# A change to a kernel

A Trainium2 kernel in raw Bass for eight cores. Each change is traced through the code before it is run; then its result is given, and at the end why.

## The inputs

From the reference program:

~~~python
kernel_name = 'mk_sandwich_d1_jaxref_2048_db4f90'
def setup_inputs(seed: int = 0):
    np.random.seed(seed)
    _w = jnp.asarray
    def _L0_attn_setup():
        import jax, jax.numpy as jnp
        import numpy as np
        N_HEADS = 32
        N_KV_HEADS = 8
        ROPE_THETA = 10000.0
        def _rope(x):
            B, S, H, D = x.shape
            inv_freq = 1.0 / ROPE_THETA ** (jnp.arange(0, D, 2, dtype=jnp.float32) / D)
            ang = jnp.arange(S, dtype=jnp.float32)[:, None] * inv_freq[None, :]
            cos = jnp.cos(ang)[None, :, None, :].astype(x.dtype)
            sin = jnp.sin(ang)[None, :, None, :].astype(x.dtype)
            x1 = x[..., 0::2]
            x2 = x[..., 1::2]
            r1 = x1 * cos - x2 * sin
            r2 = x1 * sin + x2 * cos
            return jnp.stack([r1, r2], axis=-1).reshape(B, S, H, D)
        key = jax.random.key(seed)
        ks = jax.random.split(key, 5)
        dim, kv_dim = (2048, 512)
        B, S = (2, 1024)
        s = 0.02
        return {'x': jax.random.normal(ks[0], (B, S, dim), dtype=jnp.float32), 'wq': jax.random.normal(ks[1], (dim, dim), dtype=jnp.float32) * s, 'wk': jax.random.normal(ks[2], (dim, kv_dim), dtype=jnp.float32) * s, 'wv': jax.random.normal(ks[3], (dim, kv_dim), dtype=jnp.float32) * s, 'wo': jax.random.normal(ks[4], (dim, dim), dtype=jnp.float32) * s}
    _L0_attn_in = _L0_attn_setup()
    def _L0_ffn_setup():
        import jax, jax.numpy as jnp
        import numpy as np
        @jax.custom_vjp
        def ste_sign(x):
            return jnp.sign(x)
        def _ste_fwd(x):
            return (jnp.sign(x), None)
        def _ste_bwd(_, g):
            return (g,)
        ste_sign.defvjp(_ste_fwd, _ste_bwd)
        D_MODEL = 2048
        D_HIDDEN = 8192
        key = jax.random.key(seed)
        k_x, k_up, k_dn = jax.random.split(key, 3)
        x = jax.random.normal(k_x, (2, 2048, D_MODEL), dtype=jnp.float32)
        up_weight = jax.random.normal(k_up, (D_HIDDEN, D_MODEL), dtype=jnp.float32) * 0.02
        down_weight = jax.random.normal(k_dn, (D_MODEL, D_HIDDEN), dtype=jnp.float32) * 0.02
        up_scale = jnp.ones((D_HIDDEN,), dtype=jnp.float32)
        down_scale = jnp.ones((D_MODEL,), dtype=jnp.float32)
        output_scale = jnp.ones((1,), dtype=jnp.float32)
        return {'x': x, 'up_weight': up_weight, 'down_weight': down_weight, 'up_scale': up_scale, 'down_scale': down_scale, 'output_scale': output_scale}
    _L0_ffn_in = _L0_ffn_setup()
    _d = {
        "L0_attn_x": _L0_attn_in["x"],
        "L0_attn_wq": _L0_attn_in["wq"],
        "L0_attn_wk": _L0_attn_in["wk"],
        "L0_attn_wv": _L0_attn_in["wv"],
        "L0_attn_wo": _L0_attn_in["wo"],
        "L0_ffn_up_weight": _L0_ffn_in["up_weight"],
        "L0_ffn_down_weight": _L0_ffn_in["down_weight"],
        "L0_ffn_up_scale": _L0_ffn_in["up_scale"],
        "L0_ffn_down_scale": _L0_ffn_in["down_scale"],
        "L0_ffn_output_scale": _L0_ffn_in["output_scale"],
    }
    _x0 = _d["L0_attn_x"]
    _d["L0_attn_x"] = jax.random.normal(jax.random.fold_in(jax.random.key(seed), 1), (2, 4096, 2048), dtype=_x0.dtype)
    del _x0
    return _d
~~~

## The kernel

This version passes the check below. Parts that the changes do not touch are left out, as marked.

~~~python
import numpy as np
from contextlib import ExitStack
import concourse.bass as bass
import concourse.mybir as mybir
from concourse.bass_utils import run_bass_kernel_spmd
F32 = mybir.dt.float32
BF16 = mybir.dt.bfloat16
AF = mybir.ActivationFunctionType
ALU = mybir.AluOpType
ENGINES = ("sync", "gpsimd", "tensor", "vector", "scalar")
KB = 1024
NT = 32
class Prog:
# ... lines 14 to 21 left out
    def sem(self, name):
        self.sems[name] = self.stack.enter_context(self.nc.semaphore(name))
        self.cnt[name] = 0
    def do(self, eng, fn, sig=None, inc=1):
# ... lines 26 to 31 left out
    def wait(self, eng, *toks):
        for tok in toks:
            if tok is None:
                continue
            sig, val = tok
            if val <= 0 or self.seen[eng].get(sig, 0) >= val:
                continue
            self.seen[eng][sig] = val
            self.buf[eng].append(("wait", sig, val))
    def now(self, sig):
        return (sig, self.cnt[sig])
    def v(self, fn):
        return self.do("vector", fn, "v")
    def s(self, fn):
        return self.do("scalar", fn, "s")
    def mm(self, out, lhsT, rhs, start, stop, sig=False):
        return self.do("tensor", lambda e: e.matmul(out, lhsT, rhs, start=start, stop=stop),
                       "t" if sig else None)
    def tr(self, out, in_, ident, sig=False):
        return self.do("tensor", lambda e: e.transpose(out, in_, ident), "t" if sig else None)
    def dma(self, eng, out, in_, sig):
        return self.do(eng, lambda e: e.dma_start(out=out, in_=in_), sig, 16)
    def flush(self):
        for eng in ENGINES:
# ... lines 56 to 68 left out
            {"sync": self.block.sync, "gpsimd": self.block.gpsimd, "tensor": self.block.tensor,
             "vector": self.block.vector, "scalar": self.block.scalar}[eng](body)
def build_nc():
# ... lines 72 to 79 stand in the diff
    ups = nc.dram_tensor("ups", [128, 64], F32, kind="ExternalInput")
    dns = nc.dram_tensor("dns", [1, 2048], F32, kind="ExternalInput")
    outsc = nc.dram_tensor("outsc", [1, 1], F32, kind="ExternalInput")
    csn = nc.dram_tensor("csn", [4096, 96], F32, kind="ExternalInput")
# ... lines 84 to 89 stand in the diff
    stack = ExitStack()
    with stack, nc.Block() as block:
        p = Prog(nc, block, stack)
# ... lines 93 to 99 stand in the diff
        epsb = at("epsb", 0.5, 1, F32)
        ebias = at("ebias", 0.5625, 1, F32)
        outs_sb = at("outs_sb", 0.625, 1, F32)
# ... lines 103 to 143 stand in the diff
        hid = [at("hida", Z + 48, 16 * 512, BF16), at("hidb", Z + 80, 16 * 512, BF16)]
        dacc = at("dacc", Z + 112, 8 * 2048, F32)
        sf_sb = at("sf_sb", Z + 176, 2048, F32)
        xr_lo = [at(f"xr_lo{i}", Z + kb, 2048, F32) for i, kb in enumerate((32, 40, 96, 104))]
        bst8 = at("bst8", 1.0625, 8 * 24, F32)
# ... lines 149 to 163 stand in the diff
            if t >= NT:
# ... lines 165 to 189 stand in the diff
        def ln_scalars(b, t_st):
            p.wait("vector", *t_st)
# ... lines 192 to 204 left out
        def front(t):
            if t >= NT:
                return
            b = t % 2
            p.wait("vector", t_x[t], bst_free[b])
            t_st = [p.v(lambda e, k=k: e.bn_stats(bst[b][:, k * 6:k * 6 + 6],
                                                  xb[b][:, k * 512:(k + 1) * 512])) for k in range(4)]
            ln_scalars(b, t_st)
            p.wait("scalar", t_x[t], xn_free[b])
            t_xn[t] = p.s(lambda e: e.activation(xn[b][:], xb[b][:], AF.Identity,
                                                 bias=mv[b][:, 4:5], scale=mv[b][:, 3:4]))
            bst_free[b] = t_xn[t]
# ... lines 217 to 223 stand in the diff
            b = t % 2
            own = t < 8
            toks = []
            for h in range(2):
                p.wait("tensor", t_xn[t], tp_free[h], t_id)
                t_tp = None
                for j in range(8):
                    ic = h * 8 + j
                    t_tp = p.tr(tpP[h][:, j * 128:(j + 1) * 128], xn[b][:, ic * 128:(ic + 1) * 128],
                                id_bf[:], sig=(j == 7))
                xn_free[b] = t_tp
# ... lines 235 to 393 stand in the diff
        ps2 = stack.enter_context(ExitStack())
        sc = [ps2.enter_context(nc.psum_tensor(f"sc{i}", [128, 1024], F32)) for i in range(3)]
# ... lines 396 to 402 stand in the diff
        t_pv = [None] * NS
        pv_free = [None]
        qt_used = {}
        now = [0]
        vec = [0.0]
        def s_mm(s):
            if s >= NS:
                return
            hf, pi, qs, k2 = steps[s]
            pp, j = pi // 4, pi % 4
            if k2 == 0 and qs == 0 and j == 0:
                for t in range(4 * hf, 4 * hf + 4):
# ... lines 415 to 421 stand in the diff
                    t_s[s] = p.mm(sc[s % 3][:, r * 512 + c * 256:r * 512 + c * 256 + 256],
                                  KT[64 * r:64 * r + 64, k0:k0 + 128],
                                  q_[64 * r:64 * r + 64, j * 512 + qs * 256:j * 512 + qs * 256 + 256],
                                  True, True, sig=(c == 1 and r == 1))
            qt_used[hf, pp] = t_s[s]
        def s_exp(s):
            if s >= NS:
                return
            p.wait("scalar", t_s[s], t_eb, t_pv[s - NE] if s >= NE else None)
            t_e[s] = p.s(lambda e: e.activation(ex[s % NE][:], sc[s % 3][:], AF.Exp,
                                                bias=ebias[:], scale=0.125))
        def s_pv(s):
            hf, pi, qs, k2 = steps[s]
            pp = pi // 4
            p.wait("tensor", t_e[s], t_ones, t_ones2)
            if k2 == 0:
# ... lines 438 to 444 stand in the diff
                        pv[:, r * 256:(r + 1) * 256], VT[:, o:o + 128],
# ... lines 446 to 449 left out
        t_ao = {}
        def s_norm(s):
            hf, pi, qs, k2 = steps[s]
# ... lines 453 to 470 stand in the diff
        def until(at_):
            while now[0] < at_ + 0.7:
                yield
        f_free = [None]
        t_wl = {}
        def load_blk(buf, dst, src, row, waits):
            t_wl[buf] = []
            for k in range(4):
                p.wait("gpsimd", *(waits[k] if waits else ()))
# ... lines 480 to 485 stand in the diff
            for ic in range(16):
# ... lines 487 to 519 stand in the diff
        xF_free = [None]
        yF_free = [None, None]
        bF_free = [None, None]
        xn2F_free = [None]
        t_x2T = [None] * 8
        t_n = [None] * 4
        def o_acc(t, q, grab):
# ... lines 527 to 529 left out
            p.wait("tensor", f_free[0])
            tk = None
            for ic in range(16):
                p.wait("tensor", t_wl["wf"][ic // 4], t_ao[0, ic])
                tk = p.mm(fP[:], aoT[0][:, ic * 512 + t * 128: ic * 512 + t * 128 + 128],
# ... lines 535 to 541 stand in the diff
            p.v(lambda e: e.tensor_copy(yF[b][:, q * 512:(q + 1) * 512], fP[:]))
            f_free[0] = p.v(lambda e: e.bn_stats(bst[b][:, q * 6:q * 6 + 6], fP[:]))
            yield from until(vec_busy(1.45))
        def o_scalars(b):
            p.wait("vector", p.now("v"))
# ... lines 547 to 554 left out
        def o_norm(t):
# ... lines 556 to 562 stand in the diff
            t_y = p.v(lambda e: e.tensor_scalar(y[:], y[:], mv[b][:, 3:4], mv[b][:, 4:5], ALU.mult, ALU.add))
            vec_busy(1.4)
# ... lines 565 to 580 left out
            vec_busy(2.8)
# ... lines 582 to 588 stand in the diff
            yield from until(vec_busy(1.5))
            t_n[t] = t_
        def o_turn(t):
            if t_n[t] is None or t_x2T[t] is not None:
                return
            for h in range(2):
                p.wait("tensor", t_n[t], f_free[0])
                t_tp = None
# ... lines 597 to 604 stand in the diff
                    bass.AP(xn2T[0], h * 8 * 512 + t * 128, [[16 * 512, 128], [512, 8], [1, 128]]),
# ... lines 606 to 623 stand in the diff
            load_panels(2, "wp2", [wo_free[0][3][0]])
            for t in (2, 3):
                while t_x2T[t] is None:
# ... lines 627 to 636 stand in the diff
            p.wait("gpsimd", *waits)
            for k in range(4):
                t_wp[q] = p.dma("gpsimd", wo_q[q][:, k * 2048:(k + 1) * 2048],
                                wo[q * 128:(q + 1) * 128, k * 2048:(k + 1) * 2048], sig)
# ... lines 641 to 643 left out
        fill = fills()
        for s in range(3):
            s_mm(s)
        s_exp(0)
# ... lines 648 to 653 stand in the diff
            s_exp(g + 3)
# ... lines 655 to 657 left out
                s_norm(g + 1)
# ... lines 659 to 665 stand in the diff
        ps3 = stack.enter_context(ExitStack())
# ... lines 667 to 669 left out
        t_xn2 = [None] * 8
# ... lines 671 to 679 left out
        def stage_w(n, k, sl, eng="sync"):
            src, row = (upw, (n // 8) * 4 + n % 8) if n % 8 < 4 else (dnw, (n // 8) * 4 + n % 8 - 4)
            p.wait(eng, stg_free[sl])
# ... lines 683 to 698 left out
        def wo_mm(t):
# ... lines 700 to 703 left out
            def one(q, ic):
                p.wait("tensor", *(t_wl["wf"] if q == 0 else [t_wp[q]]))
                p.wait("tensor", t_ao[1, ic])
# ... lines 707 to 721 left out
        def wo_ln(t):
# ... lines 723 to 747 left out
            p.wait("sync", t_xn2[t])
        def wo_turn(t):
            b = t % 2
            wT = woP[b].ap().bitcast(BF16)
            p.wait("tensor", t_xn2[t])
            for h in range(2):
# ... lines 754 to 760 left out
                p.wait("vector", t_tp)
# ... lines 762 to 766 left out
        p.wait("scalar", *att)
# ... lines 768 to 775 stand in the diff
        sign_w(0, 0, 0)
# ... lines 777 to 792 left out
        o_done = t_w[7][3]
# ... lines 794 to 797 left out
        t_da = {}
# ... lines 799 to 805 stand in the diff
        def up(n, hcl, s_):
            U = (n // 8) % 2
            hc = (n % 8) * 4 + hcl
            a = hc % 2
            tk = None
            p.wait("tensor", acc_free[U, a * 2 + s_])
            for ic in range(16):
                p.wait("tensor", t_sign[n, ic // 4])
                tk = p.mm(half[U][:, a * 1024 + s_ * 512: a * 1024 + (s_ + 1) * 512],
# ... lines 815 to 818 left out
            p.wait("vector", tk, t_ups, hid_free[s_])
# ... lines 820 to 824 left out
        def down(n, gr, i, j, bank=None):
# ... lines 826 to 828 left out
            if j == 0:
                p.wait("tensor", acc_free[hb, ib])
# ... lines 831 to 884 left out
        p.wait("tensor", *t_x2T[0:4])
# ... lines 886 to 888 left out
        p.wait("sync", t_x2T[7])
# ... lines 890 to 894 left out
        p.wait("tensor", *t_x2T[4:8])
# ... lines 896 to 899 left out
        for qt in range(4):
            U = qt % 2
# ... lines 902 to 953 left out
        p.wait("sync", p.now("so"))
# ... lines 955 to 958 left out
    for pp in range(4):
# ... lines 960 to 966 left out
    csn = np.zeros((4096, 96), np.float32)
# ... lines 968 to 971 left out
def make_in_maps(L0_attn_x, L0_attn_wq, L0_attn_wk, L0_attn_wv, L0_attn_wo,
# ... lines 973 to 975 left out
    def rows(w):
        return np.ascontiguousarray(np.asarray(w).reshape(16, 128, 512).transpose(1, 0, 2)).reshape(128, 8192)
    wq_h = np.asarray(L0_attn_wq).reshape(2048, 32, 64)[:, heads].reshape(16, 128, 4, 512)
# ... lines 979 to 985 stand in the diff
        np.asarray(L0_ffn_down_weight).reshape(4, 512, 4, 16, 128).transpose(2, 0, 4, 3, 1)).reshape(2048, 8192)
    ups = np.ascontiguousarray(np.asarray(L0_ffn_up_scale).reshape(64, 128).T)
    in_maps = []
    for c in range(8):
# ... lines 990 to 996 stand in the diff
            "csn": _tables(qc),
# ... lines 998 to 1009 left out
~~~

## The check

Each version is built for the chip and then run in the instruction-level simulator with its race detector on. The run must end, and the outputs must be finite and agree with the reference within bounds. A version can fail by a data race, a semaphore race, a deadlock, NaN or inf, wrong values, a read of memory that it has not written, or a refusal by the build. The simulator fills memory that was never written with NaN and refuses most reads of bytes that still belong to an earlier tile. The race detector takes semaphore waits and drains, with what follows from them, as order. Queue order serves between TensorE's matmuls and transposes, except in the row-tile case below; on another engine it does not order a compute instruction's write after an earlier compute instruction's read, whatever the distance. It also counts as data races, when nothing orders them, two engines on one PSUM bank and 32-partition quadrant, reads included; two matmuls from different row tiles of one tiling mode into one bank and quadrant; and two Pool instructions in which different Q7 cores both read or both write the same 16 partitions, the cores being counted from each operand's start partition. A wait on an engine's compute instruction covers its earlier compute instructions. Most reads of SBUF or PSUM bytes last written under another tensor's name are refused, padding included.

## Change 1, to the kernel above

~~~diff
--- before.py
+++ after.py
@@ -72,8 +72,7 @@
     nc = bass.Bass("TRN2", target_bir_lowering=False)
     x = nc.dram_tensor("x", [4096, 2048], F32, kind="ExternalInput")
     wq = nc.dram_tensor("wq", [4 * 128, 8192], F32, kind="ExternalInput")
-    wk = nc.dram_tensor("wk", [128, 8192], F32, kind="ExternalInput")
-    wv = nc.dram_tensor("wv", [128, 8192], F32, kind="ExternalInput")
+    wkv = nc.dram_tensor("wkv", [2 * 128, 8192], F32, kind="ExternalInput")
     wo = nc.dram_tensor("wo", [4 * 128, 8192], F32, kind="ExternalInput")
     upw = nc.dram_tensor("upw", [2048, 8192], F32, kind="ExternalInput")
     dnw = nc.dram_tensor("dnw", [2048, 8192], F32, kind="ExternalInput")
@@ -84,6 +83,7 @@
     ident = nc.dram_tensor("ident", [128, 128], F32, kind="ExternalInput")
     out = nc.dram_tensor("out", [1024, 2048], F32, kind="ExternalOutput")
     xr2sp = nc.dram_tensor("xr2sp", [1024, 2048], F32, kind="Internal")
+    xsp = nc.dram_tensor("xsp", [24 * 128, 2048], BF16, kind="Internal")
     base = ((nc.sbuf_base + 63) // 64) * 64
     def at(name, kb, cols, dt, parts=128):
         return nc.alloc_sbuf_tensor_at(name, [parts, cols], dt, offset=base + int(kb * KB))
@@ -93,7 +93,7 @@
         for s in ("t", "v", "s", "x0", "x1", "cs0", "cs1", "cs2", "cs3", "cso", "c0", "c1", "g", "idl", "wql",
                   "wa0", "wa1", "wa2", "wa3", "wb0", "wb1", "wb2", "wb3", "wf0", "wf1", "wf2", "wf3",
                   "wp1", "wp2", "wp3", "sg0", "sg1", "sg2", "sg3",
-                  "xr0", "xr1", "xr2", "xr3", "sp0", "sp1", "sp2", "so"):
+                  "xr0", "xr1", "xr2", "xr3", "sp0", "sp1", "sp2", "so", "xs0", "xs1", "xs2", "rl0", "rl1"):
             p.sem(s)
         id_bf = at("id_bf", 0, 128, BF16)
         ups_sb = at("ups_sb", 0.25, 64, F32)
@@ -103,41 +103,43 @@
         bst = [at(f"bst{i}", 0.6875 + 0.125 * i, 24, F32) for i in range(2)]
         mv = [at(f"mv{i}", 0.9375 + 0.0625 * i, 8, F32) for i in range(2)]
         cs_own = at("cs_own", 1.0625, 8 * 96, F32)
-        kqF = at("kqF", 4.0625, 512, BF16)
-        Z = 5.125
+        Z = 4.125
         KT = at("KT", Z, 4 * 4096, BF16)
-        VT = at("VT", Z + 32, 32 * 768, BF16)
+        VT = at("VT", Z + 32, 4 * 32 * 192, BF16)
         xnT_own = at("xnT_own", Z + 80, 16 * 1024, BF16)
         aoT = [at(f"aoT{i}", Z + 128 + 16 * i, 16 * 512, BF16) for i in range(2)]
-        QTa = [at(f"QTa{i}", Z + 160 + 4 * i, 4 * 512, BF16) for i in range(2)]
-        QTb = [at(f"QTb{i}", Z + 168 + 4 * i, 4 * 512, BF16) for i in range(4)]
-        wstg = [at(f"wstg{i}", Z + 48 + 8 * i, 2048, F32) for i in range(4)]
-        wq0_sb = at("wq0_sb", Z + 64, 16 * 512, BF16)
-        wk_sb = at("wk_sb", Z + 112, 16 * 512, BF16)
-        wv_sb = at("wv_sb", Z + 128, 16 * 512, BF16)
-        xb = [at(f"xb{i}", Z + 144 + 8 * i, 2048, F32) for i in range(2)]
-        xn = [at(f"xn{i}", Z + 172 + 4 * i, 2048, BF16) for i in range(2)]
-        xnT_rg = [at(f"xnT_rg{i}", Z + 180 + 4 * i, 2048, BF16) for i in range(2)]
-        rpS = [at(f"rpS{i}", Z + 188 + 2 * i, 512, F32) for i in range(2)]
-        kqS = [at(f"kqS{i}", Z + 192 + i, 512, BF16) for i in range(4)]
-        cs_rg = [at(f"cs_rg{i}", Z + 196 + 0.375 * i, 96, F32) for i in range(4)]
+        QT = [[at(f"QT{h}{i}", Z + 160 + 8 * h + 4 * i, 4 * 512, BF16) for i in range(2)] for h in range(2)]
+        wstg = [at(f"wstg{i}", Z + kb, 2048, F32) for i, kb in enumerate((56, 64, 72, 184))]
+        wkv0 = at("wkv0", Z + 112, 16 * 512, BF16)
+        wq0 = [at(f"wq0_{i}", Z + 128 + 16 * i, 16 * 512, BF16) for i in range(2)]
+        xb = [at(f"xb{i}", Z + 16 + 8 * i, 2048, F32) for i in range(2)]
+        xn = [at(f"xn{i}", Z + 176 + 4 * i, 2048, BF16) for i in range(2)]
+        xnT_rg = [at(f"xnT_rg{i}", Z + 56 + 4 * i, 2048, BF16) for i in range(3)]
+        rpS = [at(f"rpS{i}", Z + 192 + 2 * i, 512, F32) for i in range(2)]
+        kS = [at(f"kS{i}", Z + 196 + 0.5 * i, 256, BF16) for i in range(2)]
+        qS = [at(f"qS{i}", Z + 197 + i, 512, BF16) for i in range(2)]
+        cs_rg = [at(f"cs_rg{i}", Z + 199 + 0.375 * i, 96, F32) for i in range(4)]
         wqA = at("wqA", Z + 112, 16 * 512, BF16)
-        wqB = at("wqB", Z + 144, 16 * 512, BF16)
+        W2 = at("W2", Z + 176, 16 * 512, BF16)
+        xnT_rl = [at(f"xnT_rl{i}", Z + 136 + 4 * i, 2048, BF16) for i in range(2)]
+        rpF = [at(f"rpF{i}", Z + 152 + 2 * i, 512, F32) for i in range(2)]
+        kqF = at("kqF", Z + 156, 512, BF16)
+        kF = at("kF", Z + 157, 256, BF16)
+        cs_f = [at(f"cs_f{i}", Z + 158 + 0.375 * i, 96, F32) for i in range(2)]
         NE = 4
-        ex = [at(f"ex{i}", Z + 184 + 2 * i, 1024, BF16) for i in range(NE)]
-        nsA = at("nsA", Z + 192, 512, F32)
-        den = at("den", Z + 196, 256, F32)
-        rpF = [at(f"rpF{i}", Z + 198 + 2 * i, 512, F32) for i in range(2)]
+        ex = [at(f"ex{i}", Z + 192 + 2 * i, 1024, BF16) for i in range(NE)]
+        nsA = at("nsA", Z + 200, 512, F32)
+        den = at("den", Z + 202, 256, F32)
         wo0 = at("wo0", Z + 80, 16 * 512, BF16)
         xn2T = [at("xn2Ta", Z + 96, 16 * 512, BF16), at("xn2Tb", Z + 32, 16 * 512, BF16)]
         yF = [at(f"yF{i}", Z + 112 + 8 * i, 2048, F32) for i in range(2)]
-        xresF = at("xresF", 1.0625, 1024, F32)
-        xn2F = at("xn2F", Z + 198, 2048, BF16)
+        xn2F = at("xn2F", Z + 160, 2048, BF16)
+        xresF = at("xresF", Z + 164, 1024, F32)
         wo_q = [wo0, at("wo1", Z + 112, 16 * 512, BF16), at("wo2", Z + 128, 16 * 512, BF16),
-                at("wo3", Z + 160, 16 * 512, BF16)]
+                at("wo3", Z + 176, 16 * 512, BF16)]
         yb = [at(f"yb{i}", Z + 8 * i, 2048, F32) for i in range(2)]
-        xres = [at(f"xres{i}", Z + 184 + 8 * i, 2048, F32) for i in range(2)]
-        xn2 = [at(f"xn2_{i}", Z + 176 + 4 * i, 2048, BF16) for i in range(2)]
+        xres = [at("xres0", Z + 160, 2048, F32), at("xres1", Z + 192, 2048, F32)]
+        xn2 = [at(f"xn2_{i}", Z + 168 + 4 * i, 2048, BF16) for i in range(2)]
         pan = [at("pan0", Z + 16, 16 * 512, BF16), at("pan1", Z, 16 * 512, BF16)]
         stg_kb = [64, 72, 184, 192]
         stg = [at(f"stg{i}", Z + stg_kb[i], 2048, F32) for i in range(4)]
@@ -149,15 +151,15 @@
         mv8 = at("mv8", 2.0, 8 * 8, F32)
         ps0 = stack.enter_context(ExitStack())
         tpP = [ps0.enter_context(nc.psum_tensor(f"tpP{i}", [128, 1024], BF16)) for i in range(2)]
-        kP = [ps0.enter_context(nc.psum_tensor(f"kP{i}", [128, 512], F32)) for i in range(2)]
-        vP = [ps0.enter_context(nc.psum_tensor(f"vP{i}", [128, 512], F32)) for i in range(2)]
-        qP = ps0.enter_context(nc.psum_tensor("qP", [128, 512], F32))
+        kvP = [ps0.enter_context(nc.psum_tensor(f"kvP{i}", [128, 512], F32)) for i in range(2)]
+        qP = [ps0.enter_context(nc.psum_tensor(f"qP{i}", [128, 512], F32)) for i in range(2)]
         ktP = ps0.enter_context(nc.psum_tensor("ktP", [128, 512], BF16))
+        qtP = ps0.enter_context(nc.psum_tensor("qtP", [128, 512], BF16))
         t_eb = p.v(lambda e: e.memset(ebias[:], -20.0))
         t_eps = p.v(lambda e: e.memset(epsb[:], 1e-5))
         t_id = p.dma("gpsimd", id_bf[:], ident[:], "idl")
         t_ones = p.do("gpsimd", lambda e: e.memset(
-            bass.AP(VT, 64, [[32 * 768, 128], [192, 40], [1, 64]]), 1.0), "g")
+            bass.AP(VT, 64, [[32 * 768, 128], [192, 64], [1, 64]]), 1.0), "g")
         t_x = [None] * NT
         xb_free = [None, None]
         def load_x(t):
@@ -165,25 +167,21 @@
                 return
             p.wait("sync", xb_free[t % 2])
             t_x[t] = p.dma("sync", xb[t % 2][:], x[t * 128:(t + 1) * 128, :], "x%d" % (t % 2))
-        stg_use = [None] * 4
-        def load_w(src, k):
-            p.wait("sync", stg_use[k])
-            return p.dma("sync", wstg[k][:], src[:, k * 2048:(k + 1) * 2048], "sg%d" % k)
-        def cast_w(dst, k, t_l):
-            eng = "vector" if k % 2 == 0 else "scalar"
+        def load_w(k):
+            return p.dma("sync", wstg[k][:], wkv[0:128, k * 2048:(k + 1) * 2048], "sg%d" % k)
+        def cast_w(k, t_l, eng):
             p.wait(eng, t_l)
-            if k % 2 == 0:
-                tok = p.v(lambda e: e.tensor_copy(dst[:, k * 2048:(k + 1) * 2048], wstg[k][:]))
-            else:
-                tok = p.s(lambda e: e.copy(dst[:, k * 2048:(k + 1) * 2048], wstg[k][:]))
-            stg_use[k] = tok
-            return tok
+            d = wkv0[:, k * 2048:(k + 1) * 2048]
+            if eng == "scalar":
+                return p.s(lambda e: e.copy(d, wstg[k][:]))
+            return p.v(lambda e: e.tensor_copy(d, wstg[k][:]))
         load_x(0)
         t_cso = p.dma("scalar", cs_own[:].rearrange("p (t c) -> p t c", c=96),
                       csn.ap()[0:1024, :].rearrange("(t p) c -> p t c", p=128), "cso")
         t_ups = p.dma("scalar", ups_sb[:], ups[:], "c0")
-        l_wk = [load_w(wk, k) for k in range(4)]
+        l_w = [load_w(k) for k in range(2)]
         load_x(1)
+        l_w += [load_w(k) for k in range(2, 4)]
         bst_free = [None, None]
         t_xn = [None] * NT
         xn_free = [None, None]
@@ -217,7 +215,8 @@
             xb_free[b] = t_xn[t]
         tp_free = [None, None]
         t_ev = [None] * NT
-        rg_free = [None, None]
+        rg_free = [None] * 3
+        t_xs = [None] * NT
         def turn(t):
             if t >= NT:
                 return
@@ -235,159 +234,149 @@
                 if own:
                     dst = bass.AP(xnT_own, h * 8 * 1024 + t * 128, [[16 * 1024, 128], [1024, 8], [1, 128]])
                 else:
-                    dst = xnT_rg[b][:, h * 1024:(h + 1) * 1024].rearrange("p (i c) -> p i c", c=128)
-                p.wait("scalar", t_tp, None if own else rg_free[b])
+                    dst = xnT_rg[t % 3][:, h * 1024:(h + 1) * 1024].rearrange("p (i c) -> p i c", c=128)
+                p.wait("scalar", t_tp)
+                if not own:
+                    p.wait("scalar", rg_free[t % 3], t_xs[t - 3], *t_w0)
                 tp_free[h] = p.s(lambda e, h=h, dst=dst: e.copy(
                     dst, tpP[h][:].rearrange("p (i c) -> p i c", c=128)))
                 toks.append(tp_free[h])
             t_ev[t] = toks
+        def spill(t):
+            if 8 <= t < NT:
+                p.wait("sync", *t_ev[t])
+                t_xs[t] = p.dma("sync", xsp[(t - 8) * 128:(t - 7) * 128, :], xnT_rg[t % 3][:], "xs%d" % (t % 3))
         cs_free = [None] * 4
         rp_free = [None]
-        kq_free = [None] * 4
-        kqF_free = [None]
-        def rope(src, cs, cso, dst, dst_free, rp, t_src, t_cs):
+        def rope(src, n, cs, cso, dst, dst_free, rp, t_src, t_cs):
             row = cs.shape[1]
-            cosA = bass.AP(cs, cso, [[row, 128], [0, 8], [1, 32], [0, 2]])
-            sinA = bass.AP(cs, cso + 32, [[row, 128], [0, 8], [2, 32], [1, 2]])
-            swap = bass.AP(src, 1, [[512, 128], [64, 8], [2, 32], [-1, 2]])
+            h = n // 64
+            cosA = bass.AP(cs, cso, [[row, 128], [0, h], [1, 32], [0, 2]])
+            sinA = bass.AP(cs, cso + 32, [[row, 128], [0, h], [2, 32], [1, 2]])
+            col = src[1]
+            swap = bass.AP(src[0], col + 1, [[512, 128], [64, h], [2, 32], [-1, 2]])
             p.wait("vector", t_src, t_cs, rp_free[0])
-            p.v(lambda e: e.tensor_tensor(rp[0][:].rearrange("p (h f q) -> p h f q", h=8, q=2),
-                                          src[:].rearrange("p (h f q) -> p h f q", h=8, q=2), cosA, ALU.mult))
-            t_b = p.v(lambda e: e.tensor_tensor(rp[1][:].rearrange("p (h f q) -> p h f q", h=8, q=2),
+            p.v(lambda e: e.tensor_tensor(rp[0][:, 0:n].rearrange("p (h f q) -> p h f q", h=h, q=2),
+                                          src[0][:, col:col + n].rearrange("p (h f q) -> p h f q", h=h, q=2),
+                                          cosA, ALU.mult))
+            t_b = p.v(lambda e: e.tensor_tensor(rp[1][:, 0:n].rearrange("p (h f q) -> p h f q", h=h, q=2),
                                                 swap, sinA, ALU.mult))
             p.wait("vector", t_b, dst_free)
-            rp_free[0] = p.v(lambda e: e.tensor_add(dst[:], rp[0][:], rp[1][:]))
+            rp_free[0] = p.v(lambda e: e.tensor_add(dst[:, 0:n], rp[0][:, 0:n], rp[1][:, 0:n]))
             return t_b, rp_free[0]
-        t_k = [None] * NT
-        t_v = [None] * NT
+        def flip(src, n, dst, t_src, pool, pool_free):
+            p.wait("tensor", t_src, pool_free)
+            t_f = None
+            for j in range(n // 128):
+                t_f = p.tr(pool[:, j * 128:(j + 1) * 128], src[:, j * 128:(j + 1) * 128], id_bf[:],
+                           sig=(j == n // 128 - 1))
+            p.wait("vector", t_f)
+            return t_f, p.v(lambda e: e.tensor_copy(dst, pool[:, 0:n].rearrange("p (j c) -> p j c", c=128)))
+        def kt_dst(blk, t):
+            return bass.AP(KT, blk * 8192 + t * 128, [[4 * 4096, 128], [4096, 2], [1, 128]])
+        def vt_dst(blk, t):
+            return bass.AP(VT, blk * 12288 + t * 192, [[32 * 768, 128], [6144, 2], [128, 2], [1, 64]])
+        def qt_dst(b, t):
+            return bass.AP(QT[t // 4][b % 2], (t % 4) * 128, [[4 * 512, 128], [512, 4], [1, 128]])
+        t_kv = [None] * NT
         t_rk = [None] * NT
-        k_free = [None, None]
-        v_free = [None, None]
+        kv_free = [[None, None], [None, None]]
+        kS_free = [None, None]
         kt_free = [None]
         t_csr = [None] * NT
+        t_kt = [None, None]
+        t_vt = [None, None]
         def xnT_of(t, ic):
             if t < 8:
                 return xnT_own[:, ic * 1024 + t * 128: ic * 1024 + t * 128 + 128]
-            return xnT_rg[t % 2][:, ic * 128:(ic + 1) * 128]
-        def k_mm(t):
+            return xnT_rg[t % 3][:, ic * 128:(ic + 1) * 128]
+        def kv_mm(t):
             b = t % 2
-            p.wait("tensor", k_free[b])
+            p.wait("tensor", *kv_free[b])
             for ic in range(16):
-                p.wait("tensor", t_ev[t][ic // 8], t_wk[ic // 4])
-                t_k[t] = p.mm(kP[b][:], xnT_of(t, ic), wk_sb[:, ic * 512:(ic + 1) * 512],
-                              ic == 0, ic == 15, sig=(ic == 15))
-        def v_mm(t):
+                p.wait("tensor", t_ev[t][ic // 8], t_w0[ic // 4])
+                t_kv[t] = p.mm(kvP[b][:], xnT_of(t, ic), wkv0[:, ic * 512:(ic + 1) * 512],
+                               ic == 0, ic == 15, sig=(ic == 15))
+            rg_free[t % 3] = t_kv[t]
+        def kv_out(t):
             b = t % 2
-            p.wait("tensor", v_free[b])
-            for ic in range(16):
-                p.wait("tensor", t_wv[ic // 4])
-                t_v[t] = p.mm(vP[b][:], xnT_of(t, ic), wv_sb[:, ic * 512:(ic + 1) * 512],
-                              ic == 0, ic == 15, sig=(ic == 15))
-            rg_free[b] = t_v[t]
-        def v_ev(t):
-            b = t % 2
-            p.wait("scalar", t_v[t])
-            if t >= 10:
-                p.wait("scalar", *stg_use)
-            if t >= 21:
-                p.wait("scalar", t_q0[7])
-            v_free[b] = p.s(lambda e: e.copy(
-                bass.AP(VT, t * 768, [[32 * 768, 128], [192, 4], [128, 2], [1, 64]]),
-                vP[b][:].rearrange("p (g a c) -> p g a c", g=4, a=2)))
-        def k_rope(t):
             if t < 8:
-                t_b, t_rk[t] = rope(kP[t % 2], cs_own, t * 96, kqS[t % 2], kq_free[t % 2], rpS, t_k[t], t_cso)
+                t_b, t_rk[t] = rope((kvP[b], 0), 256, cs_own, t * 96, kS[b], kS_free[b], rpS, t_kv[t], t_cso)
             else:
-                t_b, t_rk[t] = rope(kP[t % 2], cs_rg[t % 4], 0, kqS[t % 2], kq_free[t % 2], rpS, t_k[t], t_csr[t])
+                t_b, t_rk[t] = rope((kvP[b], 0), 256, cs_rg[t % 4], 0, kS[b], kS_free[b], rpS, t_kv[t], t_csr[t])
                 cs_free[t % 4] = t_b
-            k_free[t % 2] = t_b
+            t_vt[0] = p.v(lambda e: e.tensor_copy(
+                vt_dst(0, t), kvP[b][:, 256:512].rearrange("p (g a c) -> p g a c", g=2, a=2)))
+            kv_free[b] = [t_b, t_vt[0]]
         def load_cs(t):
             if t < 8 or t >= NT:
                 return
             p.wait("sync", cs_free[t % 4])
             t_csr[t] = p.dma("sync", cs_rg[t % 4][:], csn[t * 128:(t + 1) * 128, :], "cs%d" % (t % 4))
-        def flip(src, dst_aps, t_src, pool, pool_free):
-            p.wait("tensor", t_src, pool_free)
-            t_f = None
-            for j in range(4):
-                t_f = p.tr(pool[:, j * 128:(j + 1) * 128], src[:, j * 128:(j + 1) * 128], id_bf[:], sig=(j == 3))
-            p.wait("vector", t_f)
-            return t_f, p.v(lambda e: e.tensor_copy(
-                dst_aps, pool[:, 0:512].rearrange("p (j c) -> p j c", c=128)))
         def k_flip(t):
-            kq_free[t % 2], kt_free[0] = flip(
-                kqS[t % 2], bass.AP(KT, t * 128, [[4 * 4096, 128], [4096, 4], [1, 128]]), t_rk[t], ktP, kt_free[0])
-        t_q0 = [None] * 8
-        t_rq0 = [None] * 8
-        q_free = [None]
+            kS_free[t % 2], kt_free[0] = flip(kS[t % 2], 256, kt_dst(0, t), t_rk[t], ktP, kt_free[0])
+            t_kt[0] = kt_free[0]
+        t_q0 = [None] * 16
+        t_rq0 = [None] * 16
+        q_free = [None, None]
+        qS_free = [None, None]
+        qt_free = [None]
         t_qt = {}
-        def qt_dst(b, t):
-            q_ = QTa[b % 2] if t < 4 else QTb[b]
-            return bass.AP(q_, (t % 4) * 128, [[4 * 512, 128], [512, 4], [1, 128]])
-        def q0_mm(t):
-            p.wait("tensor", t_wq0, q_free[0])
+        def q0_mm(i):
+            b, t = i // 8, i % 8
+            p.wait("tensor", t_wq0[b], q_free[i % 2])
             for ic in range(16):
-                t_q0[t] = p.mm(qP[:], xnT_own[:, ic * 1024 + t * 128: ic * 1024 + t * 128 + 128],
-                               wq0_sb[:, ic * 512:(ic + 1) * 512], ic == 0, ic == 15, sig=(ic == 15))
-        def q0_rope(t):
-            q_free[0], t_rq0[t] = rope(qP, cs_own, t * 96, kqS[2 + t % 2], kq_free[2 + t % 2], rpS, t_q0[t], t_cso)
-        def q0_flip(t):
-            kq_free[2 + t % 2], kt_free[0] = flip(kqS[2 + t % 2], qt_dst(0, t), t_rq0[t], ktP, kt_free[0])
-            t_qt[0, t] = kt_free[0]
+                t_q0[i] = p.mm(qP[i % 2][:], xnT_own[:, ic * 1024 + t * 128: ic * 1024 + t * 128 + 128],
+                               wq0[b][:, ic * 512:(ic + 1) * 512], ic == 0, ic == 15, sig=(ic == 15))
+        def q0_rope(i):
+            q_free[i % 2], t_rq0[i] = rope((qP[i % 2], 0), 512, cs_own, (i % 8) * 96, qS[i % 2], qS_free[i % 2],
+                                           rpS, t_q0[i], t_cso)
+        def q0_flip(i):
+            qS_free[i % 2], qt_free[0] = flip(qS[i % 2], 512, qt_dst(i // 8, i % 8), t_rq0[i], qtP, qt_free[0])
+            t_qt[i // 8, i % 8] = qt_free[0]
+        for t in range(8, 12):
+            load_cs(t)
+        t_wq0 = []
+        for b in range(2):
+            for k in range(4):
+                tok = p.dma("gpsimd", wq0[b][:, k * 2048:(k + 1) * 2048],
+                            wq[b * 128:(b + 1) * 128, k * 2048:(k + 1) * 2048], "wql")
+            t_wq0.append(tok)
+            if b == 0:
+                p.wait("gpsimd", tok)
         front(0)
-        t_wk = [cast_w(wk_sb, k, l_wk[k]) for k in range(4)]
+        load_x(2)
         turn(0)
-        load_x(2)
-        l_wv = [load_w(wv, k) for k in range(4)]
+        t_w0 = [cast_w(k, l_w[k], ("vector", "scalar")[k % 2]) for k in range(4)]
         front(1)
         load_x(3)
-        for t in range(8, 12):
-            load_cs(t)
-        k_mm(0)
-        turn(1)
-        k_rope(0)
-        front(2)
-        k_mm(1)
-        k_flip(0)
-        turn(2)
-        k_rope(1)
-        k_mm(2)
-        k_flip(1)
-        t_wv = [cast_w(wv_sb, k, l_wv[k]) for k in range(4)]
-        k_rope(2)
-        load_x(4)
-        front(3)
-        turn(3)
-        for t in range(2):
-            v_mm(t)
-            v_ev(t)
-        load_x(5)
-        p.wait("gpsimd", *stg_use)
-        for k in range(4):
-            t_wq0 = p.dma("gpsimd", wq0_sb[:, k * 2048:(k + 1) * 2048], wq[0:128, k * 2048:(k + 1) * 2048], "wql")
-        for t in range(2, NT):
+        qi = 0
+        for t in range(NT):
             front(t + 2)
             load_x(t + 4)
-            if t >= 3:
+            if t == 0:
+                kv_mm(0)
+                turn(1)
+            else:
                 turn(t + 1)
-                k_mm(t)
-            if t >= 3:
+                kv_mm(t)
+            spill(t + 1)
+            if t >= 1:
                 k_flip(t - 1)
-            if 9 <= t < 17:
-                q0_flip(t - 9)
-            v_mm(t)
-            if t >= 3:
-                k_rope(t)
-            if t >= 8:
-                load_cs(t + 4)
-            v_ev(t)
-            if 8 <= t < 16:
-                q0_mm(t - 8)
-                q0_rope(t - 8)
+            if qi >= 1:
+                q0_flip(qi - 1)
+            kv_out(t)
+            load_cs(t + 4 if t >= 8 else 0)
+            if t >= 8 and qi < 16 and t % 3 != 2:
+                q0_mm(qi)
+                q0_rope(qi)
+                qi += 1
         k_flip(NT - 1)
-        p.wait("gpsimd", t_q0[7])
+        if qi == 16 and (1, 7) not in t_qt:
+            q0_flip(15)
+        p.wait("gpsimd", p.now("s"), p.now("t"))
         t_ones2 = p.do("gpsimd", lambda e: e.memset(
-            bass.AP(VT, 40 * 192 + 64, [[32 * 768, 128], [192, 88], [1, 64]]), 1.0), "g")
+            bass.AP(VT, 64 * 192 + 64, [[32 * 768, 128], [192, 64], [1, 64]]), 1.0), "g")
         stage1 = (p.now("v"), p.now("s"), p.now("t"))
         p.wait("tensor", *stage1)
         ps0.close()
@@ -396,7 +385,8 @@
         pv = ps2.enter_context(nc.psum_tensor("pv", [128, 512], F32))
         fP = ps2.enter_context(nc.psum_tensor("fP", [128, 512], F32))
         fT = fP.ap().bitcast(BF16)
-        steps = [(hf, pi, qs, k2) for hf in range(2) for pi in range(16) for qs in range(2) for k2 in range(16)]
+        steps = [(hf, pi, qs, k2) for blk in range(2) for hf in range(2) for pi in range(8 * blk, 8 * blk + 8)
+                 for qs in range(2) for k2 in range(16)]
         NS = len(steps)
         t_s = [None] * NS
         t_e = [None] * NS
@@ -415,7 +405,8 @@
                     p.wait("tensor", t_qt[pp, t])
             if s >= 3:
                 p.wait("tensor", t_e[s - 3])
-            q_ = QTa[pp % 2] if hf == 0 else QTb[pp]
+                p.wait("tensor", t_kt[pp // 2], t_vt[pp // 2])
+            q_ = QT[hf][pp % 2]
             for c in range(2):
                 for r in range(2):
                     k0 = pp * 4096 + (2 * k2 + c) * 128
@@ -438,7 +429,7 @@
                 p.wait("tensor", pv_free[0])
             for c in range(2):
                 for r in range(2):
-                    o = (2 * k2 + c) * 768 + pp * 192 + 64 * r
+                    o = pp * 6144 + (2 * k2 + c) * 192 + 64 * r
                     first = k2 == 0 and c == 0
                     last = k2 == 15 and c == 1
                     t_pv[s] = p.do("tensor", lambda e, o=o, r=r, c=c, first=first, last=last: e.matmul(
@@ -453,18 +444,28 @@
             p.wait("vector", t_pv[s], ns_free[0])
             t_a = p.v(lambda e: e.tensor_copy(nsA[:], pv[:]))
             pv_free[0] = t_a
+            vec_busy(0.8)
+            behind.append(s_divide(t_a, hf, pi, qs))
+        def s_divide(t_a, hf, pi, qs):
+            yield
             p.wait("vector", t_a)
             p.v(lambda e: e.tensor_copy(den[0:64, :], nsA[64:128, 0:256]))
             t_d = p.v(lambda e: e.tensor_copy(den[64:128, :], nsA[0:64, 256:512]))
+            vec_busy(0.7)
+            yield
             p.wait("vector", t_d)
             t_r = p.v(lambda e: e.reciprocal(den[:], den[:]))
+            vec_busy(1.8)
+            yield
+            yield
             p.wait("vector", t_r)
             lo = pi * 512 + qs * 256
             p.v(lambda e: e.tensor_tensor(aoT[hf][0:64, lo:lo + 256], nsA[0:64, 0:256], den[0:64, :], ALU.mult))
             ns_free[0] = p.v(lambda e: e.tensor_tensor(
                 aoT[hf][64:128, lo:lo + 256], nsA[64:128, 256:512], den[64:128, :], ALU.mult))
             t_ao[hf, pi] = ns_free[0]
-            vec[0] = max(vec[0], now[0]) + 4.2
+            vec_busy(0.8)
+        behind = []
         def vec_busy(us):
             vec[0] = max(vec[0], now[0] + 0.5) + us
             return vec[0]
@@ -480,6 +481,10 @@
                 t_wl[buf].append(p.dma("gpsimd", dst[:, k * 2048:(k + 1) * 2048],
                                        src[row * 128:(row + 1) * 128, k * 2048:(k + 1) * 2048],
                                        "%s%d" % (buf, k)))
+        kqF_free = [None]
+        kF_free = [None]
+        h_free = [None, None]
+        cf_free = [None, None]
         def q_tile(b, t, buf, w_sb):
             p.wait("tensor", f_free[0])
             tk = None
@@ -487,33 +492,90 @@
                 p.wait("tensor", t_wl[buf][ic // 4])
                 tk = p.mm(fP[:], xnT_own[:, ic * 1024 + t * 128: ic * 1024 + t * 128 + 128],
                           w_sb[:, ic * 512:(ic + 1) * 512], ic == 0, ic == 15, sig=(ic == 15))
-                yield
-            t_b, t_r = rope(fP, cs_own, t * 96, kqF, kqF_free[0], rpF, tk, t_cso)
+                yield 1
+            t_b, t_r = rope((fP, 0), 512, cs_own, t * 96, kqF, kqF_free[0], rpF, tk, t_cso)
             yield from until(vec_busy(2.1))
-            if t < 4 and b >= 2:
-                yield from until(128 * (b - 1))
-                p.wait("vector", qt_used[0, b - 2])
-            kqF_free[0], f_free[0] = flip(kqF, qt_dst(b, t), t_r, fT, t_b)
+            yield from until(256 * (t // 4) + 128 * (b - 1))
+            p.wait("vector", qt_used[t // 4, b - 2])
+            kqF_free[0], f_free[0] = flip(kqF, 512, qt_dst(b, t), t_r, fT, t_b)
             t_qt[b, t] = f_free[0]
+            print('q',b,t,now[0],end='; ')
             yield from until(vec_busy(0.5))
             return tk
+        def kv_fill():
+            rl_free = [None, None]
+            t_rl = [None] * NT
+            t_cf = [None] * NT
+            s1 = (p.now("t"), p.now("v"), p.now("s"))
+            def reload(t):
+                if t >= NT:
+                    return
+                p.wait("sync", *s1)
+                p.wait("sync", cf_free[t % 2])
+                t_cf[t] = p.dma("sync", cs_f[t % 2][:], csn[t * 128:(t + 1) * 128, :], "cs%d" % (t % 2))
+                if t >= 8:
+                    p.wait("sync", rl_free[t % 2], t_xs[t])
+                    t_rl[t] = p.dma("sync", xnT_rl[t % 2][:], xsp[(t - 8) * 128:(t - 7) * 128, :],
+                                    "rl%d" % (t % 2))
+            load_blk("wb", W2, wkv, 1, [s1] * 4)
+            load_blk("wa", wqA, wq, 2, [s1] * 4)
+            reload(0)
+            reload(1)
+            reload(8)
+            reload(9)
+            yield from until(12)
+            tv = None
+            for t in range(NT):
+                a = t % 2
+                for part, hb in ((0, a), (1, 1 - a)):
+                    p.wait("tensor", h_free[hb], t_rl[t], f_free[0])
+                    tk = None
+                    for ic in range(16):
+                        p.wait("tensor", t_wl["wb"][ic // 4])
+                        lhs = (xnT_own[:, ic * 1024 + t * 128: ic * 1024 + t * 128 + 128] if t < 8
+                               else xnT_rl[a][:, ic * 128:(ic + 1) * 128])
+                        tk = p.mm(fP[:, hb * 256:(hb + 1) * 256], lhs,
+                                  W2[:, ic * 512 + part * 256:ic * 512 + part * 256 + 256],
+                                  ic == 0, ic == 15, sig=(ic == 15))
+                        yield 0.5
+                    if part == 0:
+                        cf_free[a], t_r = rope((fP, hb * 256), 256, cs_f[a], 0, kF, kF_free[0], rpF, tk, t_cf[t])
+                        rdy = vec_busy(1.3)
+                    else:
+                        if t >= 8:
+                            rl_free[a] = tk
+                        p.wait("vector", tk)
+                        t_vt[1] = h_free[hb] = p.v(lambda e, t=t, hb=hb: e.tensor_copy(
+                            vt_dst(1, t), fP[:, hb * 256:(hb + 1) * 256].rearrange(
+                                "p (g a c) -> p g a c", g=2, a=2)))
+                        rv = vec_busy(0.5)
+                print('kv',t,now[0],end=';')
+                if t + 2 < 8 or t + 2 >= 10:
+                    reload(t + 2)
+                yield from until(rdy)
+                kF_free[0], h_free[a] = flip(kF, 256, kt_dst(1, t), t_r, fT[:, a * 512:(a + 1) * 512], cf_free[a])
+                t_kt[1] = h_free[a]
+                yield 0.25
+                vec_busy(0.4)
+                yield from until(rv)
+            kv_done[0] = tk
+            print('kv end',now[0])
+            f_free[0] = h_free[0]
+            p.wait("tensor", h_free[1])
+        kv_done = [None]
         def q_fill():
-            s1 = [(p.now("t"), p.now("v"), p.now("s"))] * 4
-            load_blk("wa", wqA, wq, 1, s1)
-            load_blk("wb", wqB, wq, 2, s1)
-            yield from until(16)
-            for t in range(0, 4):
-                tk = yield from q_tile(1, t, "wa", wqA)
-            load_blk("wa", wqA, wq, 3, [(tk,)] * 4)
-            for t in (4, 0, 1, 2, 3, 5, 6):
-                yield from q_tile(2, t, "wb", wqB)
+            yield from kv_fill()
+            load_blk("wb", W2, wq, 3, [(kv_done[0],)] * 4)
             for t in range(0, 8):
-                tk = yield from q_tile(3, t, "wa", wqA)
-            load_blk("wa", wqA, wq, 1, [(tk,)] * 4)
-            yield from q_tile(2, 7, "wb", wqB)
-            for t in range(4, 8):
-                tk = yield from q_tile(1, t, "wa", wqA)
+                yield from q_tile(2, t, "wa", wqA)
+            for t in range(0, 8):
+                tk = yield from q_tile(3, t, "wb", W2)
             wo_free[0] = [(tk,)] * 4
+            load_blk("wf", wo0, wo, 0, wo_free[0])
+            load_panels(3, "wp3", [tk])
+            t_qdone[0] = p.now("v")
+            yield from until(768)
+        t_qdone = [None]
         wo_free = [None]
         t_x2 = [None] * 8
         t_sp = [None] * 8
@@ -535,7 +597,7 @@
                           wo0[:, ic * 512:(ic + 1) * 512], ic == 0, ic == 15, sig=(ic == 15 or (grab and ic % 4 == 3)))
                 if grab and ic % 4 == 3:
                     wo_free[0][ic // 4] = (tk,)
-                yield
+                yield 1
             while t >= 2 and t_n[t - 2] is None:
                 yield
             p.wait("vector", tk, yF_free[b], bF_free[b], t_sp[t - 2] if t >= 2 else None)
@@ -556,7 +618,7 @@
             b = t % 2
             y = yF[b]
             def load_xh(c):
-                p.wait("sync", xF_free[0], t_xn[NT - 1], t_qt[1, 7])
+                p.wait("sync", xF_free[0], t_xn[NT - 1], qt_used[0, 3])
                 return p.dma("sync", xresF[:], x[t * 128:(t + 1) * 128, c * 1024:(c + 1) * 1024], "x0")
             t_xr = load_xh(0)
             yield from o_scalars(b)
@@ -582,7 +644,7 @@
             yield from o_scalars(b)
             while t >= 1 and t_x2T[t - 1] is None:
                 yield
-            p.wait("vector", xn2F_free[0])
+            p.wait("vector", xn2F_free[0], qt_used[0, 2])
             t_ = p.v(lambda e: e.tensor_scalar(xn2F[:], y[:], mv[b][:, 3:4], mv[b][:, 4:5], ALU.mult, ALU.add))
             bF_free[b] = t_
             yF_free[b] = t_
@@ -597,8 +659,8 @@
                 for j in range(8):
                     t_tp = p.tr(fT[:, j * 128:(j + 1) * 128], xn2F[:, (h * 8 + j) * 128:(h * 8 + j + 1) * 128],
                                 id_bf[:], sig=(j == 7))
-                    if j == 3:
-                        yield
+                    if j % 4 == 3:
+                        yield 1
                 xn2F_free[0] = t_tp
                 p.wait("vector", t_tp)
                 f_free[0] = p.v(lambda e, h=h: e.tensor_copy(
@@ -606,18 +668,16 @@
                     fT[:, 0:1024].rearrange("p (i c) -> p i c", c=128)))
                 yield from until(vec_busy(1.0))
             t_x2T[t] = f_free[0]
-        behind = []
+            print('x2T',t,now[0],end='; ')
         def o_fill():
             for a in (0, 2):
                 for q in range(4):
-                    load_blk("wf", wo0, wo, q, wo_free[0])
-                    if a == 2 and q == 2:
-                        load_panels(3, "wp3", [qt_used[1, 1]])
-                    if a == 0 and q == 0:
-                        yield from until(now[0] + 14)
+                    if a or q:
+                        load_blk("wf", wo0, wo, q, wo_free[0])
                     wo_free[0] = [None] * 4
                     for t in (a, a + 1):
                         yield from o_acc(t, q, t == a + 1)
+                        print("acc",t,q,now[0])
                         if q == 3:
                             behind.append(o_norm(t))
             load_blk("wf", wo0, wo, 0, wo_free[0])
@@ -627,10 +687,16 @@
                     yield
                     yield from o_turn(t)
             load_panels(1, "wp1", [t_n[2], t_n[3], t_sp[2], t_sp[3]])
+        credit = [0.0]
         def step():
-            next(fill, None)
+            credit[0] = min(credit[0] + 1.5, 2.0)
+            while credit[0] > 0:
+                c = next(fill, None)
+                if c is None:
+                    break
+                credit[0] -= c
             for g in list(behind):
-                if next(g, 1):
+                if next(g, 1) == 1:
                     behind.remove(g)
         t_wp = [None] * 4
         def load_panels(q, sig, waits):
@@ -648,6 +714,9 @@
         s_exp(1)
         for g in range(0, NS, 2):
             now[0] = g
+            while g + 4 >= NS // 2 and kv_done[0] is None:
+                now[0] += 1
+                step()
             s_mm(g + 3)
             s_mm(g + 4)
             s_exp(g + 2)
@@ -659,7 +728,7 @@
             step()
             now[0] = g + 1
             step()
-        while t_x2T[3] is None:
+        while t_x2T[3] is None or behind:
             now[0] += 1
             step()
         ps2.close()
@@ -768,8 +837,9 @@
         p.wait("vector", *att)
         stage_w(0, 0, 0)
         stage_w(0, 1, 1)
+        p.wait("sync", t_x2T[3], xF_free[0])
         load_res(4)
-        p.wait("sync", t_ao[1, 15], xn2F_free[0])
+        p.wait("sync", t_ao[1, 15])
         load_res(5)
         wo_mm(4)
         wo_ln(4)
@@ -799,7 +869,7 @@
         t_bn = {}
         xr_tok = {}
         hid_free = [None, None]
-        p.wait("sync", t_sp[6], t_sp[7], t_xn2[6], t_xn2[7])
+        p.wait("sync", o_done, t_sp[6], t_sp[7], t_xn2[6], t_xn2[7])
         p.wait("scalar", t_x2[6], t_x2[7])
         load_panel(1)
         t_outs = p.dma("sync", outs_sb[:], bass.AP(outsc, 0, [[0, 128], [1, 1]]), "c1")
@@ -979,7 +1049,9 @@
     wq_h = np.ascontiguousarray(wq_h.transpose(2, 1, 0, 3)).reshape(512, 8192)
     wo_h = np.asarray(L0_attn_wo).reshape(32, 64, 2048)[heads].reshape(16, 128, 4, 512)
     wo_h = np.ascontiguousarray(wo_h.transpose(2, 1, 0, 3)).reshape(512, 8192)
-    wk_h, wv_h = rows(L0_attn_wk), rows(L0_attn_wv)
+    wkv_h = np.concatenate([rows(np.concatenate([np.asarray(L0_attn_wk)[:, 256 * h:256 * h + 256],
+                                                 np.asarray(L0_attn_wv)[:, 256 * h:256 * h + 256]], axis=1))
+                            for h in range(2)])
     upl = np.ascontiguousarray(
         np.asarray(L0_ffn_up_weight).reshape(16, 512, 16, 128).transpose(0, 3, 2, 1)).reshape(2048, 8192)
     dnl = np.ascontiguousarray(
@@ -990,7 +1062,7 @@
         b, qc = c // 4, c % 4
         in_maps.append({
             "x": np.ascontiguousarray(np.roll(np.asarray(L0_attn_x[b]), -qc * 1024, axis=0)),
-            "wq": wq_h, "wk": wk_h, "wv": wv_h, "wo": wo_h,
+            "wq": wq_h, "wkv": wkv_h, "wo": wo_h,
             "upw": upl, "dnw": dnl, "ups": ups,
             "dns": np.asarray(L0_ffn_down_scale).reshape(1, 2048),
             "outsc": np.asarray(L0_ffn_output_scale).reshape(1, 1),
~~~

### Trace

Step 1. The hunks in order.
- DRAM: `wk` and `wv` become `wkv` [256, 8192]; a bf16 spill tensor `xsp` of 24 × 128 rows is added.
- Semaphores `xs0..2`, `rl0`, `rl1` are added.
- SBUF map: Z goes from 5.125 to 4.125, `VT` is reordered per pair, and many tiles move (`QT`, `wstg`, `wkv0`, `wq0`, `xb`, `xnT_rg`, `W2`, `xnT_rl`, `rpF`, `kF`, `cs_f`, `ex`, `xres`).
- Stage 0 PSUM: `kvP`×2, `qP`×2, `ktP`, `qtP`.
- The ones memsets now cover 64 blocks each.
- Weight loads and casts are rewritten. `turn` uses three `xnT_rg` slots and `spill` is new.
- `rope` and `flip` take a width. `kv_mm`, `kv_out` and `q0_*` are reworked, as is the stage 0 loop.
- Attention steps are reordered by `blk`; `s_mm` waits on `t_kt` and `t_vt`; `s_norm` is split into a generator.
- `kv_fill` is new; `q_fill` is reordered; yields carry credits; prints are added.
- The tail waits and the host packing change.

Step 2. Space. The highest new tile is `den` at Z+202, 1 KiB long, so it ends at Z+203 = 207.125 KiB past `base`. Before, `rpF[1]` ended at Z+202 with Z = 5.125, also 207.125 KiB. The top is unchanged. `cs_own` ends at 1.0625+3 = 4.0625, below Z = 4.125.

Step 3. Stage 0 overlays. `KT` block 0 takes 2×4096 bf16 = 16 KiB, Z to Z+16; `xb` sits at Z+16..32, the upper half. `VT` block 0 takes 2·6144·2 B = 24 KiB, Z+32..56; `wstg` 0..2 are at Z+56..80 and `xnT_rg` at Z+56..68. `t_ones` writes 64 blocks of 192 columns, exactly the first 24 KiB, so it misses `wstg`. Can `xnT_rg` overwrite `wstg` before the casts? `p.wait("scalar", rg_free[t % 3], t_xs[t - 3], *t_w0)` closes that.

Step 4. Slot reuse of `xnT_rg`. At t=8, `t_xs[5]` is None and slot 2 is fresh. At t=11, slot 2 waits for `rg_free[2]` (kv_mm(8)) and `t_xs[8]`. At t=31, slot 1 waits for `t_xs[28]`. Each `xs` semaphore therefore has one DMA in flight, and no wait on it is ambiguous.

Step 5. `wql`. Four DMAs raise it to 64, and gpsimd waits for that before issuing the next four, which reach 128. Tensor waits at 64 and 128, both full totals.

Step 6. The second ones memset. Spills 29, 30 and 31 read slots 2, 0 and 1 (Z+64, Z+56, Z+60). `t_ones2` starts at column 64·192+64, byte Z+56 KiB+128 B, and strides to the end of `VT`, over all three slots. Who orders the DMA reads before the memset? The wait is `p.wait("gpsimd", p.now("s"), p.now("t"))`. Scalar's last spill wait is `t_xs[28]`, taken in `turn(31)`. Tensor waits on no spill. The `sync` queue's own wait on `t_xs[29]` comes only in `reload(29)`, much later. The completion of these DMAs is shown by their own semaphores reaching the full count, not by `s` or `t`, and no printed line before the memset waits for `t_xs[29..31]`. A Pool write over bytes that three DMAs may still read is unordered: a data race.

Step 7. Block 1 V copies. `vt_dst(1, 0)` also writes from Z+56 with a vector wait on `tk` only. `s1` holds t, v and s, not the `xs` counts, so the spill that reads Z+56 is unordered against this copy too.

Step 8. `ktP` and `qtP` are each 1 KiB. Whether raw PSUM allocation pads them to separate banks is not shown, so no verdict is taken from them.

Step 9. `kv_fill` and the bank of `fP`. `fP` is [128, 512] F32, 2 KiB, one bank. For t=0, a=0: part 0 accumulates into columns 0..255. Then `rope((fP, 0), ...)` has vector read those columns in two `tensor_tensor` ops. Part 1 issues `p.wait("tensor", h_free[hb], t_rl[t], f_free[0])` with hb=1; all three are None at t=0. Its matmuls write columns 256..511. Does any line place the rope reads before them? `cf_free[a]`, the rope token, is passed to tensor only in the later `flip`. TensorE thus writes and VectorE reads the same bank in all quadrants without order. The Trainium skill's PSUM page says that disjoint columns of one bank and quadrant still collide, and that guarding should be by bank and quadrant. A middle trip, t=9, a=1: part 1 has hb=0 and waits on `h_free[0]`, the flip of tile 8, which says nothing about tile 9's rope. The last trip, t=31, has the same shape.

Step 10. The converse case at the end of a tile: the V copy reads half 1-a while the `flip` transposes write half a through `fT`. `flip` waits for `t_r` and `cf_free[a]`, both issued on vector before the V copy, so they do not cover it. The same bank is shared unordered again.

Step 11. Accumulation. Part 1's start clears the written bits of the bank, but part 0's group has already ended in queue order and its data stays. Values would be right apart from the collisions.

Step 12. Does the schedule starve block 1? A kv tile costs 32 × 0.5 = 16 credits at 1.5 per step, about 11 to 13 steps; 32 tiles end near step 400, and the loop at `g + 4 >= NS // 2` forces completion anyway. Q tiles cost about 16 steps: (2, 0..3) finish near 470, before 512; (3, 0..3) near 600, before 640; the last near 660, before 768. So no missing `t_qt` key is apparent. `rpF` at Z+152 lies in `aoT[1]` for pi ≥ 8, written only after step 768, past the last rope.

Step 13. `xnT_rl` at Z+136..144 lies under `aoT[0]` for pi ≥ 8, first written after step 512, when `kv_done` is set. That overlay holds. The prints only write text while building.

Step 14. Weighing. The build and the waits appear sound. Two unordered sets stand on every schedule: the `t_ones2` memset over spill sources 29..31 (and the first block 1 V copies over that of spill 30), and the split-bank use of `fP` in `kv_fill`. The memset comes first in the program. The forecast is that the race detector reports a data race, at the memset or at the `fP` bank.

Verdict before the run: it fails with a data race (chance of passing: 4 in 100).

### Result

The version failed with a data race.

~~~text
RaceCondition: Single-core race (core 0)
WRITE(VT_55) without proper synchronization with prior op READ(xnT_rg2_76) that updates xs2 to 128, but this WRITE only waited on xs2 >= 112. The prior op is SDMA packets on HWDGE queue of SP (qSPDynamicHW) engines 0,1,2,3,4,5,6,7,8,9,10,11,12,13,14,15 (#81 on engine 0).
Prior Instruction I-312 :  SP DMACopy out=[dt.bfloat16@xsp_set+5505024:[[2048, 128], [1, 2048]]] in=[dt.bfloat16@xnT_rg2_76_set:[[2048, 128], [1, 2048]]] queue=qSPDynamicHW mode=Copy oob_is_err=True cce_op=AluOpType.bypass single_packet=False ant_dge_precooked=True  update:S[xs2]+=16
Current Instruction I-812 :  PL Memset out=[dt.bfloat16@VT_55_set+12352:[[24576, 128], [192, 64], [1, 64]]] mode=Const constant=16256  update:S[g]++1
~~~

## Trying a fix

Step 6 found it: the `t_ones2` memset on `VT` waits only on s and t, so xs2 is known to 112 through `t_xs[26]`, while spill 29 of `xnT_rg2` raises it to 128. Steps 9 and 10, and both `cs_f` slots loaded twice, need mending too.

~~~diff
--- before.py
+++ after.py
@@ -375,5 +375,5 @@
         if qi == 16 and (1, 7) not in t_qt:
             q0_flip(15)
-        p.wait("gpsimd", p.now("s"), p.now("t"))
+        p.wait("gpsimd", p.now("s"), p.now("t"), *t_xs[NT - 3:])
         t_ones2 = p.do("gpsimd", lambda e: e.memset(
             bass.AP(VT, 64 * 192 + 64, [[32 * 768, 128], [192, 64], [1, 64]]), 1.0), "g")
@@ -508,5 +508,5 @@
             t_cf = [None] * NT
             s1 = (p.now("t"), p.now("v"), p.now("s"))
-            def reload(t):
+            def load_cf(t):
                 if t >= NT:
                     return
@@ -514,5 +514,7 @@
                 p.wait("sync", cf_free[t % 2])
                 t_cf[t] = p.dma("sync", cs_f[t % 2][:], csn[t * 128:(t + 1) * 128, :], "cs%d" % (t % 2))
-                if t >= 8:
+            def reload(t):
+                if 8 <= t < NT:
+                    p.wait("sync", *s1)
                     p.wait("sync", rl_free[t % 2], t_xs[t])
                     t_rl[t] = p.dma("sync", xnT_rl[t % 2][:], xsp[(t - 8) * 128:(t - 7) * 128, :],
@@ -520,6 +522,6 @@
             load_blk("wb", W2, wkv, 1, [s1] * 4)
             load_blk("wa", wqA, wq, 2, [s1] * 4)
-            reload(0)
-            reload(1)
+            load_cf(0)
+            load_cf(1)
             reload(8)
             reload(9)
@@ -529,5 +531,5 @@
                 a = t % 2
                 for part, hb in ((0, a), (1, 1 - a)):
-                    p.wait("tensor", h_free[hb], t_rl[t], f_free[0])
+                    p.wait("tensor", *h_free, t_rl[t], f_free[0], cf_free[a] if part == 1 else None)
                     tk = None
                     for ic in range(16):
@@ -551,7 +553,9 @@
                         rv = vec_busy(0.5)
                 print('kv',t,now[0],end=';')
-                if t + 2 < 8 or t + 2 >= 10:
+                load_cf(t + 2)
+                if t + 2 >= 10:
                     reload(t + 2)
                 yield from until(rdy)
+                p.wait("tensor", h_free[1 - a])
                 kF_free[0], h_free[a] = flip(kF, 256, kt_dst(1, t), t_r, fT[:, a * 512:(a + 1) * 512], cf_free[a])
                 t_kt[1] = h_free[a]
~~~

The memset now follows spills 29 to 31, and the `W2` loads behind it carry that order to the V copies. Each TensorE use of the `fP` bank follows VectorE's last read, and each table tile is loaded once its slot is free. The new waits name tokens already emitted, so no cycle arises, and the step schedule is unchanged. Left-out lines of the tail and its moved tiles remain the main risk. Chance of passing: 66 in 100.

The patched version failed with a data race.

~~~text
RaceCondition: Single-core race (core 0)
WRITE(xresF_109) without proper synchronization with prior op WRITE(xresF_109) that updates x0 to 288, but this WRITE only waited on x0 >= 272. Both are SDMA packets (numbered per (queue, engine) ring, over the whole run, in the order their producers registered them): prior is packets on HWDGE queue of SP (qSPDynamicHW) engines 0,1,2,3,4,5,6,7,8,9,10,11,12,13,14,15 (#141 on engine 0); current is packets on HWDGE queue of SP (qSPDynamicHW) engines 0,1,2,3,4,5,6,7,8,9,10,11,12,13,14,15 (#142 on engine 0): same ring (engine 0), but no packet from #141 up to (not including) #142 carries DMB or WB, [cut]
[cut]
~~~

### A second try, on top of the first

The first fault is gone; a second one that it hid shows. The 16 even-tile loads bring x0 to 256 and the two halves of `o_norm(0)` to 272 and 288, so the current write is most likely the first half of `o_norm(1)`. `load_xh` waits on `xF_free[0]`, still the token of the half at 272, since the next token exists only once the later add is emitted, likely in the left-out lines. Generators in `behind` interleave: `credit[0] = min(credit[0] + 1.5, 2.0)` lets `o_acc(1, 3)` spend its 16 yields in about 11 steps instead of 16, so `o_norm(1)` starts before `o_norm(0)` is through. A repair must keep one tile at a time on `xresF`, whatever the pace; `t_n[t - 1]`, set at the end, is the printed mark.

~~~diff
--- before.py
+++ after.py
@@ -622,4 +622,6 @@
             b = t % 2
             y = yF[b]
+            while t >= 1 and t_n[t - 1] is None:
+                yield
             def load_xh(c):
                 p.wait("sync", xF_free[0], t_xn[NT - 1], qt_used[0, 3])
~~~

With `o_norm(t - 1)` emitted to its end before `load_xh` runs, `xF_free[0]` should name the last reader of `xresF`, and each load follows the one before. The new loop cannot close a cycle by itself: `o_norm(t - 1)` never waits for `o_norm(t)`. It delays later tiles, and the loop until `behind` is empty absorbs that. Remaining risk is a `t_x2T` turn that left-out lines offer only once, and tail overlays not yet simulated. Chance of passing: 66 in 100.

The patched version passed the check.

The runs confirm the memset order and the single-tile use of `xresF`; the patched version was not run on a chip. Waiting for `t_n[t - 1]` cures the second fault with more order than needed, since the add that frees `xresF` comes earlier, a point guessed at from left-out lines. The added `h_free` and `cf_free` waits end the split-bank overlap of `fP`, which was itself an unordered use of one bank by two engines. The `fP` and `cs_f` hunks were not tested alone.

## Why change 1 failed

By the Trainium skill's DMA page, only the full completion count orders a DMA against later work. Before the change, the `xnT_rg` slots lay at Z+180, outside `VT`, and nothing spilled them, so waits on engine counts covered their readers. A chip would be exposed too, since a late spill could store ones into `xsp`; how often is not run.

The wait on `t_xs[29..31]` also covers the block 1 V copies: the same Pool queue issues the `W2` loads after it, and the matmuls before each copy wait for those loads.

The second fault has another rule: a free token read while the program is emitted names only the last use emitted so far. When two generators share one buffer, a stale token lets one overwrite what the other has just loaded. Before the change, the slower pace of one yield per step seems to have kept `o_norm(0)` and `o_norm(1)` apart; no printed line did. This is inferred, since the lines that renew `xF_free` are left out. The same change of pace therefore needs an explicit condition between the generators.

The trace in hindsight. The forecast was right, and by the right cause: Step 6 decided it. Step 7's V copies were a real second writer; the patched version orders them through the `W2` loads. Steps 9 and 10, the split `fP` bank, were never reported by a run, and their waits were in place before the first run that got past the memset. Step 8 gave no verdict; the patched version leaves `ktP` and `qtP` alone and passes, so the check finds no collision there.

The trace missed two faults. `reload(8)` and `reload(9)` load `cs_f` slots that `reload(0)` and `reload(1)` have just filled, and the loop then skips tiles 8 and 9, so the tables would be wrong; Step 11's right values and Step 14's sound waits overlook this. Step 12 weighed the new pace only against starvation, not against generators that share `xresF`. Its step counts were estimates.

To carry over. When a change adds a DMA that reads a ring of SBUF slots and a later tensor reuses those bytes, check that the new writer is ordered, by its own wait or through a chain of waits, after the last DMA of every slot it overlaps, since the ring's own reuse waits stop one round short. When it changes the pace of interleaved generators, check that each buffer they share is guarded by a condition and not by the old timing.
